# A change to a kernel

A Trainium2 kernel in raw Bass. Each change is traced through the code before it is run; then its result is given, and at the end why.

## The inputs

From the reference program:

~~~python
kernel_name = 'mk_adaln_d2_jaxref_r8_750dd2'
~~~

The reference program's inputs, by name, type and shape:

~~~text
L0_attn_x: float32 [16, 256, 128]
L0_attn_A: float32 [16]
L0_attn_W_b: float32 [16, 128]
L0_attn_b_b: float32 [16]
L0_attn_W_c: float32 [128, 16]
L0_attn_b_c: float32 [128]
L0_attn_D: float32 [128]
L0_attn_W_t: float32 [1, 128]
L0_attn_b_t: float32 [1]
L0_attn_W_o: float32 [128, 128]
L0_attn_b_o: float32 [128]
L0_ffn_gate_weight: float32 [8, 128]
L0_ffn_gate_up_proj: float32 [8, 256, 128]
L0_ffn_down_proj: float32 [8, 128, 128]
L0_ffn_similarity_matrix: float32 [8, 8]
L0_c: float32 [16, 128]
L0_wmod: float32 [128, 768]
L1_attn_w_q: float32 [128, 128]
L1_attn_w_k: float32 [128, 128]
L1_attn_w_v: float32 [128, 128]
L1_attn_w_o: float32 [128, 128]
L1_attn_rel_emb: float32 [65, 8]
L1_ffn_Wr1: float32 [128, 32]
L1_ffn_br1: float32 [32]
L1_ffn_Wr2: float32 [32, 8]
L1_ffn_br2: float32 [8]
L1_ffn_Ws1: float32 [128, 512]
L1_ffn_bs1: float32 [512]
L1_ffn_Ws2: float32 [512, 128]
L1_ffn_bs2: float32 [128]
L1_ffn_We1: float32 [8, 128, 512]
L1_ffn_be1: float32 [8, 512]
L1_ffn_We2: float32 [8, 512, 128]
L1_ffn_be2: float32 [8, 128]
L1_c: float32 [16, 128]
L1_wmod: float32 [128, 768]
~~~

## The kernel

This version passes the check below. Parts that the changes do not touch are left out, as marked.

~~~python
from contextlib import ExitStack
import concourse.bass as bass
from concourse import mybir
F32 = mybir.dt.float32
BF16 = mybir.dt.bfloat16
U32 = mybir.dt.uint32
ALU = mybir.AluOpType
ACT = mybir.ActivationFunctionType
AX = mybir.AxisListType.X
P = 128
B, S, D = 16, 256, 128
TOK = B * S
NT = TOK // P
CH = 512
NC = TOK // CH
TPC = CH // P
N = 16
H, HD = 16, 8
REL = 32
EPS = 1e-5
NEG = -1e18
# ... lines 22 to 25 left out
THRESHOLD = 0.7
RANK_AT = 0
# ... lines 28 to 36 stand in the diff
OB = I1 + I1 + KB1
GT = 256
UT = 4
NG = (2 * TOK + E * (GT - 1)) // GT
FULL = (NG - 1) // UT
# ... lines 42 to 44 left out
def build(nc, A, out):
    ctx = ExitStack()
    with ctx:
        def sb(name, shape, dt=F32):
            return ctx.enter_context(nc.sbuf_tensor("sb_" + name, shape, dt))
        def sem(name):
            return ctx.enter_context(nc.semaphore(name))
        bank = [ctx.enter_context(nc.psum_tensor(f"bank{i}", [P, 512], F32)) for i in range(8)]
# ... lines 53 to 57 left out
        identb = sb("identb", [P, P], BF16)
        ones = sb("ones", [P, P])
# ... lines 60 to 68 left out
        XN = sb("XN", [P, 2, TPC, D])
        epsc = sb("epsc", [P, 1])
        TMP = sb("TMP", [P, 2, CH])
        ARENA = 154 * 1024 // 4
        arena = sb("arena", [P, ARENA])
        class Region:
            def __init__(self, at=0):
                self.at = at
            def take(self, n, dt=F32):
                words = n if dt == F32 else (n + 1) // 2
                v = arena[:, self.at:self.at + words]
                self.at += words
                assert self.at <= ARENA, self.at * 4
                return v if dt == F32 else v.bitcast(BF16)
        R = Region()
# ... lines 84 to 86 left out
        R = Region(dense_base)
# ... lines 88 to 105 left out
        R = Region(dense_base)
# ... lines 107 to 126 left out
        R = Region(moe_base)
# ... lines 128 to 145 left out
        R = Region(moe_units)
# ... lines 147 to 152 left out
        R = Region(dense_base)
# ... lines 154 to 158 left out
        RT_2 = R.take(2 * CH).rearrange("p (s n) -> p s n", s=2)
        QR = R.take(2 * CH).rearrange("p (s n) -> p s n", s=2)
        KR = R.take(2 * CH).rearrange("p (s n) -> p s n", s=2)
        HI = R.take(4 * CH, BF16).rearrange("p (s w n) -> p s w n", s=2, w=2)
        LO = R.take(4 * CH, BF16).rearrange("p (s w n) -> p s w n", s=2, w=2)
# ... lines 164 to 177 stand in the diff
        rel0r = R.take(HD)
        rel0c = R.take(1)
# ... lines 180 to 194 stand in the diff
        CX = R.take(2 * CH).rearrange("p (s n) -> p s n", s=2)
        selp = R.take(NP * P).rearrange("p (c n) -> p c n", c=NP)
        woT1 = R.take(D)
        gD = scratch("gates", [4, B, D])
        qD = scratch("q_parts", [H, 3 * HD, TOK], BF16)
        kD = scratch("k_parts", [H, 3 * HD, TOK], BF16)
        vD = scratch("v_rows", [TOK, H * VW])
        cD = scratch("context", [H * VW, TOK])
        rD = scratch("context_rel", [P, TOK])
# ... lines 204 to 227 left out
        s_y = sem("s_y")
# ... lines 229 to 254 left out
        s_zero = sem("s_zero")
        s_din = sem("s_din")
        s_din7 = sem("s_din7")
# ... lines 258 to 264 stand in the diff
        s_bl = sem("s_bl")
        s_r1 = sem("s_r1")
        s_mx = sem("s_mx")
# ... lines 268 to 270 left out
        s_mr = sem("s_mr")
        s_r2 = sem("s_r2")
        s_ex = sem("s_ex")
        s_pv = sem("s_pv")
        s_pe = sem("s_pe")
        s_rl = sem("s_rl")
        s_re = sem("s_re")
        s_cst = [sem("s_cst0"), sem("s_cst1")]
        s_rst = sem("s_rst")
# ... lines 280 to 316 left out
        def wait(eng, s, v):
            if isinstance(v, int) and v <= 0:
                return
            eng.wait_ge(s, v)
        @block.sync
        def _(sp):
            n = [0]
            def const(dst, src):
                sp.dma_start(dst, src).then_inc(s_const, 16)
                n[0] += 1
            sp.dma_start(cT[:, :, :], A["cT"]).then_inc(s_cw, 16)
            sp.dma_start(wmod[:, :, :], A["wmod"]).then_inc(s_cw, 16)
            for c in range(NC):
                sp.dma_start(X[:, c * TPC:(c + 1) * TPC, :],
                             A["x"][c * CH:(c + 1) * CH, :].rearrange("(t p) d -> p t d", p=P)).then_inc(s_x[c], 16)
# ... lines 332 to 343 left out
            assert n[0] == 12
            half = NG * GT // 8
            for x in range(8):
                sp.dma_start(xsD[x * half:(x + 1) * half, :], A["padding"]).then_inc(s_pad, 16)
            for dst, src in ((relk[:, :, :], A["relk"]), (GTf[0:25, :], A["gt"]), (rel0r[:, :], A["rel0r"]),
# ... lines 349 to 356 stand in the diff
            sp.dma_start(GATE[:, :, :, :].rearrange("p g b f -> p (g b f)"),
                         gD[0:2].rearrange("g b f -> (g b f)").partition_broadcast(P)).then_inc(s_gld, 16)
            sp.wait_ge(s_yr, NC)
            for dst, src in ((gateT[:, :], A["gateT"]), (sim[:, :, :], A["sim"]), (iota[:, :], A["iota"])):
                sp.dma_start(dst, src).then_inc(s_wm[0], 16)
            def w0_load(e, k):
                sp.dma_start(W0[:, k, :], A["w0"][e]).then_inc(s_w[0][k], 16)
# ... lines 364 to 370 left out
            sp.dma_start(GATE[:, :, :, :].rearrange("p g b f -> p (g b f)"),
                         gD[2:4].rearrange("g b f -> (g b f)").partition_broadcast(P)).then_inc(s_gld, 16)
# ... lines 373 to 386 stand in the diff
                sp.wait_ge(s_v, c + 1)
                k = c % 2
                for w, dst, parts in ((0, qD, (HI, HI, LO)), (1, kD, (HI, LO, HI))):
                    for r, src in enumerate(parts):
                        sp.dma_start(dst[:, HD * r:HD * (r + 1), c * CH:(c + 1) * CH], src[:, k, w, :]
                                     ).then_inc(s_qst[k], 16)
                sp.dma_start(vD[c * CH:(c + 1) * CH, :].rearrange("(t p) n -> p t n", p=P),
# ... lines 394 to 411 stand in the diff
                    s, hb = w % 2, w // 2
# ... lines 413 to 440 stand in the diff
            sp.dma_start(DN[0:H * (NP - 1), :], values[:, HD, 0:part].rearrange("h (c t) -> c h t", c=NP - 1)
                         ).then_inc(s_din, 16)
            sp.dma_start(selp[:, :, :], A["selp"]).then_inc(s_wo, 16)
            sp.dma_start(woT1[:, :], A["woT1"]).then_inc(s_wo, 16)
            for k, (lo, hi) in enumerate(((0, 2 * CH), (2 * CH, part))):
                sp.dma_start(C1[:, lo:hi], values[:, 0:HD, lo:hi]).then_inc(s_cin[k], 16)
                sp.dma_start(R1[:, lo:hi], rD[:, lo:hi]).then_inc(s_cin[k], 16)
            store_values(NP - 1)
            for k in range(2):
                sp.wait_ge(s_cst[k], 16 * 8 * NP)
# ... lines 451 to 457 stand in the diff
                sp.dma_start(dst, src).then_inc(s_wm[1], 16)
            for dst, src in ((rowid[:, :, :], A["rowid"]), (steps[:, :, :], A["steps"]), (below[:, :], A["below"])):
                sp.dma_start(dst, src).then_inc(s_wm[1], 16)
            sp.wait_ge(s_yr, 2 * NC)
            sp.dma_start(W1S[:, :], A["w1s"]).then_inc(s_sw, 16)
            def load_tile(j, k):
# ... lines 464 to 466 left out
                sp.dma_start(W1[:, k, :], A["w1"][bass.ds(e, 1)].rearrange("o p n -> p (o n)")).then_inc(s_ew[k], 16)
# ... lines 468 to 481 left out
            for c in range(NC):
                for k in range(2):
                    at = k * TOK + c * CH
                    sp.dma_start(YG[k][:, c * TPC:(c + 1) * TPC, :],
                                 yD[at:at + CH, :].rearrange("(t p) d -> p t d", p=P)).then_inc(s_yl[c], 16)
# ... lines 487 to 492 left out
        def _(pool):
            nc.gpsimd.memset(WBpad[:, 0:112], 0.0)
            nc.gpsimd.memset(WBpad[:, 128:240], 0.0)
# ... lines 496 to 503 stand in the diff
                xs = X[:, c * TPC:(c + 1) * TPC, :].rearrange("p t f -> p (t f)")
                nc.gpsimd.tensor_tensor(xs, xs, TMP[:, c % 2, :], ALU.add).then_inc(s_yr, 1)
            for c in range(NC):
                residual(c, c)
            for c in range(NC):
# ... lines 509 to 517 left out
                nc.gpsimd.tensor_tensor(xs, xs, TMP[:, c % 2, :], ALU.add).then_inc(s_r0, 1)
            for c in range(NC):
                k = c % 2
                pool.wait_ge(s_rot, 5 * c + 2)
                wait(pool, s_lo, 2 * (c - 1))
# ... lines 523 to 565 left out
            for c in range(NC):
                pool.wait_ge(s_yl[c], 32)
                cs = slice(c * TPC, (c + 1) * TPC)
                nc.gpsimd.tensor_tensor(YG[1][:, cs, :], YG[1][:, cs, :],
                                        w2[:, cs].unsqueeze(2).to_broadcast([P, TPC, D]), ALU.mult).then_inc(s_y2, 1)
        @block.scalar
        def _(act):
            act.wait_ge(s_cw, 32)
            nc.scalar.activation(scT[:, :, :], cT[:, :, :], ACT.Silu).then_inc(s_cm, 1)
            def layer_norm(n, then=None):
                l, first = n // 2, 3 * (n % 2)
# ... lines 577 to 600 left out
            def moe0(i, first):
                for j in range(2 * NC):
                    u = i * 2 * NC + j
                    act.wait_ge(s_up[0], u + 1)
                    wait(act, s_hm, u - 1)
# ... lines 606 to 610 left out
            for c in range(NC):
                k = c % 2
                if c >= 2:
                    act.wait_ge(s_qst[k], 16 * 7 * (c // 2))
# ... lines 615 to 652 stand in the diff
                    wait(act, s_m1, c)
                    nc.scalar.activation(RT1[0:32, c % 2, :], bank[3 + c % 2][0:32, :], ACT.Relu, bias=br1[0:32, :]
# ... lines 655 to 665 left out
            for c in range(NC):
                wait(act, s_sdn, c - 1)
# ... lines 668 to 673 left out
            def hidden(j, k):
                wait(act, s_dn[1], j - 1)
# ... lines 676 to 687 left out
            for c in range(NC):
                act.wait_ge(s_yl[c], 32)
                for t in range(TPC):
                    T = c * TPC + t
# ... lines 692 to 694 left out
        def _(dve):
# ... lines 696 to 738 left out
            def normalise(n):
                dve.wait_ge(s_sd, n + 1)
                link(v.reciprocal(RSTD[:, :], SD[:, :]))
                for c in range(NC):
                    wait(dve, s_tr, n * NC + c - 1)
                    for t in range(TPC):
                        T = c * TPC + t
# ... lines 746 to 856 left out
            def accumulate(m, u, j, src):
                c = j % NC
                dve.wait_ge(s_dn[m], u + 1)
                wait(dve, s_acc[m], u - NC + 1 + (NC if m else 0))
                for t in range(TPC):
                    T = c * TPC + t
# ... lines 863 to 866 left out
            def step_weights(m, i, table, e0, n):
                wait(dve, s_acc[m], e0)
                ins = v.tensor_copy(wstep[:, 0:n, :], table)
                ins.then_inc(s_ws[m], 1)
            def moe0(i, last=False):
                step_weights(0, i, WD[:, bass.ds(2 * i, 2), :], i * 2 * NC, 2)
                dve.wait_ge(s_ws[0], i + 1)
                for j in range(2 * NC):
                    u = i * 2 * NC + j
                    dve.wait_ge(s_act[0], u + 1)
                    wait(dve, s_dn[0], u - 1)
# ... lines 878 to 888 left out
                statistics(c)
# ... lines 890 to 896 stand in the diff
            link(v.tensor_tensor(GTf[0:25, :], GTf[0:25, :], GTB[0:25, :], ALU.subtract))
            link(v.tensor_scalar(GTf[0:25, :], GTf[0:25, :], half_mask[0:25, :], None, ALU.mult))
            link(v.tensor_scalar(rel0c[0:25, :], half_mask[0:25, :], -1.0, 1.0, ALU.mult, ALU.add))
            v.scalar_tensor_tensor(out=GTB[0:25, :], in0=GTB[0:25, :], scalar=rel0c[0:25, :], in1=GTf[0:25, :],
# ... lines 901 to 907 left out
            for c in range(NC):
# ... lines 909 to 923 left out
                wait(dve, s_lo, 2 * (c - 1))
# ... lines 925 to 929 left out
                for t in range(TPC):
                    ins = v.tensor_tensor(VT[:, k, t, :].rearrange("p (h v) -> p h v", v=VW)[:, :, 0:HD],
                                          bank[4][:, t * D:(t + 1) * D].rearrange("p (h v) -> p h v", v=HD),
# ... lines 933 to 953 stand in the diff
                dve.wait_ge(s_tm, i + 1)
# ... lines 955 to 978 stand in the diff
                    dve.wait_ge(s_din7, 16)
                    v.reciprocal(DR7[0:H, :], DN7[0:H, :]).then_inc(s_dr, 1)
                if c < NC:
                    dve.wait_ge(s_cr, c + 1)
                    dve.wait_ge(s_db, c + 1)
                    wait(dve, s_y, NC + c - 1)
                    v.tensor_tensor(CX[:, c % 2, :], chunk(C1, c), bank[c % 2][:, :], ALU.mult).then_inc(s_cx, 1)
                if c:
                    dve.wait_ge(s_y, NC + c)
                    gated(c - 1, bank[6 + (c - 1) % 2][:, :].rearrange("p (b t f) -> p b t f", b=2, t=2), 0, NC)
                if c >= 2:
# ... lines 990 to 1008 left out
            v.tensor_copy(tot[:, :].unsqueeze(2), IN[:, :, NT - 1:NT]).then_inc(s_tot, 1)
# ... lines 1010 to 1046 left out
            def tile_in(j, k):
                dve.wait_ge(s_xp, j + 1)
                if not isinstance(j, int) or j >= UT:
                    dve.wait_ge(s_yo[k], 32 * (j // UT) if isinstance(j, int) else step[0] * 32 + (32 if k < step[1] else 0))
                v.tensor_copy(rid[:, k, :].unsqueeze(2), XR[:, k, :, D:RW])
                wait(dve, s_up[1], 2 * (j - 1))
                v.tensor_copy(XT[:, k % 2, :], bank[4 + k % 2][:, 0:GT]).then_inc(s_xt, 1)
            def results(j, k):
                dve.wait_ge(s_dn[1], j + 1)
                v.tensor_tensor(YS[:, k, :, :], bank[6 + k % 2][:, 0:GT].rearrange("p (r n) -> p r n", r=2),
                                W1[:, k, OB:OB + D].unsqueeze(1).to_broadcast([P, 2, D]), ALU.add).then_inc(s_ys, 1)
# ... lines 1058 to 1068 left out
            last = FULL * UT
# ... lines 1070 to 1082 left out
        def _(pe):
            mm = nc.tensor.matmul
# ... lines 1085 to 1087 left out
            for l in range(2):
                for m in range(6):
                    at = (l * 6 + m) * B
                    mm(bank[0][:, at:at + B], wmod[:, l, m * D:(m + 1) * D], scT[:, l, :], start=True, stop=True)
            for l in range(2):
                for g, m in ((0, 2), (1, 5)):
                    at = (2 * l + g) * D
# ... lines 1095 to 1111 left out
            mm(bank[5][:, 0:D], ones[0:1, :], crow[0:1, :], start=True, stop=True).then_inc(s_y0, 1)
# ... lines 1113 to 1120 left out
            for c in range(NC):
                pe.wait_ge(s_hs, c // 4 + 1)
                wait(pe, s_gt, c - 1)
                for t in range(TPC):
                    T = c * TPC + t
                    b = T // 2
                    dst = bank[6 + c % 2][:, t * D:(t + 1) * D]
                    at = (T % 2) * P
# ... lines 1129 to 1141 left out
            mm(bank[7][:, 0:E], ones[:, :], cnt[:, :], start=True, stop=True).then_inc(s_cnt, 1)
            def down0(u, j):
                k = (j // NC) % 2
                pe.wait_ge(s_hm, u + 1)
                wait(pe, s_acc[0], u - 1)
# ... lines 1147 to 1150 left out
            def moe0(i):
                for j in range(2 * NC):
# ... lines 1153 to 1156 left out
                    wait(pe, s_hm, u - 1)
# ... lines 1158 to 1168 left out
            for c in range(NC):
                pe.wait_ge(s_hT, 3 * NC)
                for w in range(4):
                    if c:
                        pe.wait_ge(s_rot, 5 * (c - 1) + w + 1)
                    mm(bank[w][:, :], Wqkv[:, w, :], chunk(hT, c), start=True, stop=True).then_inc(s_pj, 1)
                wait(pe, s_v, c)
                for t in range(TPC):
                    T = c * TPC + t
# ... lines 1178 to 1235 stand in the diff
                wait(pe, s_nm, i)
                for g in range(2):
# ... lines 1238 to 1313 stand in the diff
            pe.wait_ge(s_dr, 1)
            for c in range(NC + 1):
                if c < NC:
                    wait(pe, s_cx, c - 1)
                    if c < NC - 1:
                        rows = slice(0, H * (NP - 1))
                        ins = mm(bank[c % 2][:, :], selp[rows, c, :], DR[rows, :], start=True, stop=True)
                    else:
                        pe.wait_ge(s_dr, 2)
                        ins = mm(bank[c % 2][:, :], selp[0:H, 0, :], DR7[0:H, :], start=True, stop=True)
                    ins.then_inc(s_db, 1)
                if c:
# ... lines 1326 to 1331 stand in the diff
                    ins.then_inc(s_y, 1)
            def route(c):
                if 1 <= c <= NC:
                    pe.wait_ge(s_hT, 3 * NC + c)
                    wait(pe, s_relu, c - 2)
# ... lines 1337 to 1340 left out
                if c >= 2:
                    pe.wait_ge(s_relu, c - 1)
                    for t in range(TPC):
                        T = (c - 2) * TPC + t
# ... lines 1345 to 1351 left out
            for c in range(NC):
                if c >= 2:
                    pe.wait_ge(s_rows, 2 * (c - 1))
                for t in range(TPC):
                    T = c * TPC + t
# ... lines 1357 to 1366 left out
            for c in range(NC + 1):
# ... lines 1368 to 1377 left out
                if c:
                    pe.wait_ge(s_sact, c * KB1)
                    wait(pe, s_sout, c - 2)
# ... lines 1381 to 1386 left out
            def transpose_tile(j, k, arrived):
                pe.wait_ge(s_xr[k], arrived)
                wait(pe, s_xt, j - 1)
# ... lines 1390 to 1392 left out
            def up_tile(j, k, arrived):
                pe.wait_ge(s_xt, j + 1)
                pe.wait_ge(s_ew[k], arrived)
                for b in range(KB1):
                    if b % 2 == 0:
                        wait(pe, s_act[1], (j - 2) * KB1 + b + 2)
# ... lines 1399 to 1402 left out
            def down_tile(j, k):
                pe.wait_ge(s_act[1], (j + 1) * KB1)
                wait(pe, s_ys, j - 1)
                for r in range(2):
                    for b in range(KB1):
                        ins = mm(bank[6 + k % 2][:, r * D:(r + 1) * D], HMT[:, k % 2, b, r * P:(r + 1) * P],
                                 W1[:, k, I1 + b * D:I1 + (b + 1) * D], start=(b == 0), stop=(b == KB1 - 1),
                                 skip_group_check=True)
# ... lines 1411 to 1423 left out
            last = FULL * UT
# ... lines 1425 to 1431 left out
def constants():
# ... lines 1433 to 1436 left out
    token = (np.arange(NT)[None, :] * P + np.arange(P)[:, None]).astype(np.float32)
    k["rowid"] = np.stack([token, token + np.float32(TOK)], axis=1)
    count = np.arange(64, dtype=np.float32)
    k["steps"] = np.tile(np.stack([count, count * np.float32(GT)])[None], (P, 1, 1))
    k["padding"] = np.zeros((NG * GT // 8, RW), dtype=np.float32)
# ... lines 1442 to 1448 stand in the diff
        k["selp"][c, :, c] = np.eye(H, dtype=np.float32)[:, :, None]
    k["selp"] = k["selp"].reshape(NP * H, NP, H * HD)
    low = np.zeros((25, 1), np.float32)
# ... lines 1452 to 1524 left out
~~~

## The check

Each version is built for the chip and then run in the instruction-level simulator with its race detector on. The run must end, and the outputs must be finite and agree with the reference within bounds. A version can fail by a data race, a semaphore race, a deadlock, NaN or inf, wrong values, a read of memory that it has not written, or a refusal by the build. The simulator fills memory that was never written with NaN and refuses most reads of bytes that still belong to an earlier tile.

## Change 1, to the kernel above

~~~diff
--- before.py
+++ after.py
@@ -28,9 +28,11 @@
 NP = B // 2
 HS = 2 * H
 X0 = 160
-QB = X0 + P
-RING = 3
-RING2 = 5
+BQ = 2 * REL
+BG = 8
+PQ = S + P
+RING = 5
+BATCH = 3
 VW = HD + 1
 LOWEST = -3e38
 W1W = I1 + I1 + KB1 + D
@@ -164,14 +166,13 @@
         VT = R.take(2 * TPC * H * VW).rearrange("p (s t n) -> p s t n", s=2, t=TPC)
         before_attention = max(R.at, scan_end, moe0_end)
         R = Region(0)
-        BH = R.take(HS * QB, BF16).rearrange("p (h q) -> p h q", h=HS)
-        BL = R.take(HS * QB, BF16).rearrange("p (h q) -> p h q", h=HS)
-        PT1 = R.take(HS * P).rearrange("p (h q) -> p h q", h=HS)
-        PT0 = R.take(HS * S).rearrange("p (h q) -> p h q", h=HS)
-        early = R.at
-        assert early >= before_attention
-        QG = R.take(HS * S, BF16).rearrange("p (h q) -> p h q", h=HS)
-        KG = R.take(HS * S, BF16).rearrange("p (h q) -> p h q", h=HS)
+        BH = R.take(2 * HS * BQ, BF16).rearrange("p (m q) -> p m q", q=BQ)
+        BL = R.take(2 * HS * BQ, BF16).rearrange("p (m q) -> p m q", q=BQ)
+        PT = R.take(HS * PQ).rearrange("p (h q) -> p h q", h=HS)
+        VS = R.take(TPC * H * VW).rearrange("p (t h v) -> p t h v", t=TPC, h=H)
+        early = max(R.at, before_attention)
+        R = Region(early)
+        QG, KG = [[R.take(HS * S, BF16).rearrange("p (h q) -> p h q", h=HS) for _ in range(2)] for _ in range(2)]
         relk = R.take(X0 * HD).rearrange("p (x d) -> p x d", d=HD)
         GTf = R.take(X0 + P)
         GTB = R.take(X0 + P, BF16)
@@ -180,15 +181,13 @@
         MX0 = R.take(HS * 8).rearrange("p (h b) -> p h b", h=HS)
         MX1 = R.take(HS * 4).rearrange("p (h b) -> p h b", h=HS)
         NM = R.take(2 * 32, BF16).rearrange("p (c n) -> p c n", c=2)
-        VS = R.take(TPC * H * VW).rearrange("p (t h v) -> p t h v", t=TPC, h=H)
-        CTS = R.take(2 * CH).rearrange("p (s n) -> p s n", s=2)
-        RS = R.take(HS * 64).rearrange("p (h i) -> p h i", h=HS)
+        CTS = [TMP[:, 0, :], TMP[:, 1, :]] + [XN[:, k, :, :].rearrange("p t d -> p (t d)") for k in range(2)]
+        RS = R.take(2 * HS * REL).rearrange("p (m a) -> p m a", a=REL)
         half_mask = R.take(1)
         attn_end = R.at
-        R = Region(0)
+        R = Region(early)
         C1 = R.take(TOK)
         R1 = R.take(TOK)
-        R = Region(early)
         DN = R.take(CH)
         DR = R.take(CH)
         DN7, DR7 = R.take(CH), R.take(CH)
@@ -258,7 +257,7 @@
         s_cr = sem("s_cr")
         s_tab = sem("s_tab")
         s_tb = sem("s_tb")
-        s_in = sem("s_in")
+        s_in = [sem("s_in0"), sem("s_in1")]
         s_vin = sem("s_vin")
         s_gen = sem("s_gen")
         s_bh = sem("s_bh")
@@ -349,8 +348,9 @@
                              (rel0c[0:25, :], A["rel0c"]), (half_mask[0:25, :], A["lowrows"])):
                 sp.dma_start(dst, src).then_inc(s_tab, 16)
             sp.wait_ge(s_zero, 1)
-            sp.dma_start(QG[24:25, :, :], A["onesrow"]).then_inc(s_tab, 16)
-            sp.dma_start(KG[25:26, :, :], A["onesrow"]).then_inc(s_tab, 16)
+            for k in range(2):
+                sp.dma_start(QG[k][24:32, :, :], A["qrows"]).then_inc(s_tab, 16)
+                sp.dma_start(KG[k][24:32, :, :], A["krows"]).then_inc(s_tab, 16)
             sp.wait_ge(s_gg, 1)
             sp.dma_start(gD.rearrange("g b f -> b g f"), GG[:, :, :]).then_inc(s_gst, 16)
             sp.wait_ge(s_gst, 16)
@@ -373,14 +373,12 @@
             for dst, src in ((Wqkv[:, :, :], A["wqkv"]), (ropes[:, :, :], A["ropes"]), (rel0[:, :], A["rel0"]),
                              (relv[:, :], A["rel0r"])):
                 sp.dma_start(dst, src).then_inc(s_wp, 16)
-            def load_pair(i, first):
+            def load_pair(i, k):
                 at = i * CH
-                if not first:
-                    sp.wait_ge(s_r2, i * 24)
-                for dst, src in ((QG, qD), (KG, kD)):
+                for dst, src in ((QG[k], qD), (KG[k], kD)):
                     sp.dma_start(dst[0:3 * HD, :, :].rearrange("p (h s) q -> p h (s q)", h=H),
-                                 src[:, :, bass.ds(at, CH)].rearrange("h r t -> r h t")).then_inc(s_in, 16)
-                sp.dma_start(QG[25:26, :, :], A["zerorow"]).then_inc(s_in, 16)
+                                 src[:, :, bass.ds(at, CH)].rearrange("h r t -> r h t")).then_inc(s_in[k], 16)
+                sp.dma_start(QG[k][25:26, :, :], A["zerorow"]).then_inc(s_in[k], 16)
             for c in range(NC):
                 sp.wait_ge(s_hi, 2 * (c + 1))
                 sp.wait_ge(s_lo, 2 * (c + 1))
@@ -394,18 +392,17 @@
                              VT[:, k, :, :]).then_inc(s_qst[k], 16)
                 if c == 1:
                     sp.wait_ge(s_qst[0], 16 * 7)
-                    load_pair(0, True)
+                    load_pair(0, 0)
             for k in range(2):
                 sp.wait_ge(s_qst[k], 16 * 7 * NC // 2)
-            def load_values(i, first):
-                if not first:
-                    sp.wait_ge(s_pv, i * 4)
+            def load_values(i):
+                wait(sp, s_pv, i * 4)
                 sp.dma_start(VS[:, :, :, :].rearrange("p t h v -> p t (h v)"),
                              vD[bass.ds(i * CH, CH), :].rearrange("(t p) n -> p t n", p=P)).then_inc(s_vin, 16)
-            def move_maxima(i):
+            def move_maxima(i, k):
                 sp.wait_ge(s_nm, i + 1)
                 for g in range(2):
-                    sp.dma_start(QG[25:26, g * H:(g + 1) * H, :].rearrange("o h q -> o (h q)"),
+                    sp.dma_start(QG[k][25:26, g * H:(g + 1) * H, :].rearrange("o h q -> o (h q)"),
                                  NM[:, g, :]).then_inc(s_mr, 16)
             def store_values(i):
                 for w in range(4):
@@ -413,28 +410,37 @@
                     sp.wait_ge(s_pe, i * 4 + w + 1)
                     at = i * CH + s * S
                     for j in range(4):
-                        src = CTS[32 * j:32 * j + VW, w % 2, :].rearrange("v (g q) -> v g q", g=2)
+                        src = CTS[w][32 * j:32 * j + VW, :].rearrange("v (g q) -> v g q", g=2)
                         sp.dma_start(
                             cD.rearrange("(g j v) t -> j v g t", g=4, j=4)[j, :, 2 * hb:2 * hb + 2, bass.ds(at, S)],
                             src).then_inc(s_cst[w % 2], 16)
             def store_relative(i):
                 sp.wait_ge(s_re, i * 4 + 4)
                 for s in range(2):
-                    for j in range(4):
-                        sp.dma_start(
-                            rD.rearrange("(h d) t -> d h t", h=H)[:, :, bass.ds(i * CH + s * S + 64 * j, 64)],
-                            RS[32 * j:32 * j + HD, :, :].rearrange("d (h s) i -> d h s i", s=2)[:, :, s, :]
-                        ).then_inc(s_rst, 16)
-            load_values(0, True)
-            move_maxima(0)
-            with sp.Fori(1, NP) as i:
-                load_pair(i, False)
+                    for t in (1, 0):
+                        for j in range(4):
+                            at = i * CH + s * S + t * P + 32 * j
+                            sp.dma_start(
+                                rD.rearrange("(h d) t -> d h t", h=H)[:, :, bass.ds(at, REL)],
+                                RS[32 * j:32 * j + HD, :, :].rearrange("d (h s t) a -> d h s t a", s=2, t=2)
+                                [:, :, s, t, :]).then_inc(s_rst, 16)
+            def pair_moves(i, k, last=False):
+                if not last:
+                    sp.wait_ge(s_r2, i * 24)
+                    load_pair(i + 1, 1 - k)
+                move_maxima(i, k)
+                store_relative(i - 1)
                 store_values(i - 1)
-                load_values(i, False)
-                move_maxima(i)
-                store_relative(i - 1)
+                load_values(i)
+            load_values(0)
+            load_pair(1, 1)
+            move_maxima(0, 0)
+            with sp.Fori(1, NP - 2, 2) as i:
+                pair_moves(i, 1)
+                pair_moves(i + 1, 0)
+            pair_moves(NP - 1, 1, last=True)
             sp.wait_ge(s_r2, 24 * NP)
-            for s, k in ((s_cst[0], 16 * 8), (s_cst[1], 16 * 8), (s_rst, 16 * 8)):
+            for s, k in ((s_cst[0], 16 * 8), (s_cst[1], 16 * 8), (s_rst, 16 * 16)):
                 sp.wait_ge(s, k * (NP - 1))
             part = (NP - 1) * CH
             values = cD.rearrange("(h v) t -> h v t", v=VW)
@@ -451,7 +457,7 @@
             sp.dma_start(DN7[0:H, :], values[:, HD, part:TOK]).then_inc(s_din7, 16)
             sp.dma_start(chunk(C1, NP - 1), values[:, 0:HD, part:TOK]).then_inc(s_cin[2], 16)
             store_relative(NP - 1)
-            sp.wait_ge(s_rst, 16 * 8 * NP)
+            sp.wait_ge(s_rst, 16 * 16 * NP)
             sp.dma_start(chunk(R1, NP - 1), chunk(rD, NP - 1)).then_inc(s_cin[2], 16)
             for dst, src in ((Wr1[:, :], A["wr1"]), (Wr2[0:33, :], A["wr2"]), (br1[0:32, :], A["br1"]),
                              (iota[:, :], A["iota"])):
@@ -496,8 +502,10 @@
             nc.gpsimd.memset(WTpad[:, 0:112], 0.0)
             nc.gpsimd.memset(WTpad[:, 128:240], 0.0)
             nc.gpsimd.memset(ones[:, :], 1.0).then_inc(s_set, 1)
-            nc.gpsimd.memset(QG[:, :, :].bitcast(F32), 0.0)
-            nc.gpsimd.memset(KG[:, :, :].bitcast(F32), 0.0).then_inc(s_zero, 1)
+            nc.gpsimd.memset(QG[0][:, :, :].bitcast(F32), 0.0)
+            nc.gpsimd.memset(KG[0][:, :, :].bitcast(F32), 0.0)
+            nc.gpsimd.memset(QG[1][:, :, :].bitcast(F32), 0.0)
+            nc.gpsimd.memset(KG[1][:, :, :].bitcast(F32), 0.0).then_inc(s_zero, 1)
             nc.gpsimd.memset(ACC[:, :, :], 0.0).then_inc(s_zero, 1)
             def residual(c, u):
                 pool.wait_ge(s_gt, u + 1)
@@ -615,38 +623,39 @@
                 for w, src in ((0, QR), (1, KR)):
                     act.wait_ge(s_rot, 5 * c + 5) if w else act.wait_ge(s_qr, c + 1)
                     nc.scalar.copy(HI[:, k, w, :], src[:, k, :]).then_inc(s_hi, 1)
-            def bias_high(i, banks=range(18)):
-                if not isinstance(i, int) and banks[0] == 0:
-                    act.wait_ge(s_r2, i * 24)
-                for g in banks:
-                    act.wait_ge(s_gen, i * 18 + g + 1)
-                    at = g * 16
-                    nc.scalar.copy(BH[:, :, at:at + 16].rearrange("p h q -> p q h"),
-                                   bank[g % RING][:, :].rearrange("p (q h) -> p q h", h=HS)).then_inc(s_bh, 1)
+            def bias_high(i):
+                for g in range(BG):
+                    act.wait_ge(s_gen, i * BG + g + 1)
+                    nc.scalar.copy(BH[:, :, 8 * g:8 * g + 8],
+                                   bank[g % RING][:, :].rearrange("p (m x) -> p m x", x=8)).then_inc(s_bh, 1)
+            def relative_out(i):
+                for w in range(4):
+                    act.wait_ge(s_rl, i * 4 + w + 1)
+                    if w == 0:
+                        wait(act, s_rst, i * 16 * 16)
+                    nc.scalar.copy(RS[:, :, 8 * w:8 * w + 8],
+                                   bank[5 + w % 2][:, :].rearrange("p (m x) -> p m x", x=8)).then_inc(s_re, 1)
+            def values_out(i):
+                for w in range(4):
+                    act.wait_ge(s_pv, i * 4 + w + 1)
+                    wait(act, s_cst[w % 2], 16 * 8 * i)
+                    nc.scalar.copy(CTS[w], bank[4 - w % 2][:, :]).then_inc(s_pe, 1)
             def exponentials(i):
                 for r in range(24):
                     act.wait_ge(s_r2, i * 24 + r + 1)
-                    dst = PT0[:, 2 * r:2 * r + 2, :] if r < 16 else PT1[:, 4 * (r - 16):4 * (r - 16) + 4, :]
+                    dst = PT[:, 2 * r:2 * r + 2, 0:S] if r < 16 else PT[:, 4 * (r - 16):4 * (r - 16) + 4, S:PQ]
                     q = S if r < 16 else P
-                    nc.scalar.activation(dst, bank[r % RING2][:, :].rearrange("p (h q) -> p h q", q=q),
+                    nc.scalar.activation(dst, bank[r % RING][:, :].rearrange("p (h q) -> p h q", q=q),
                                          ACT.Exp).then_inc(s_ex, 1)
-            def values_out(i, units=range(4)):
-                for w in units:
-                    act.wait_ge(s_pv, i * 4 + w + 1)
-                    v = 16 * 4 * (2 * i + w // 2)
-                    wait(act, s_cst[w % 2], v)
-                    nc.scalar.copy(CTS[:, w % 2, :], bank[4 - w % 2][:, :]).then_inc(s_pe, 1)
             bias_high(0)
             exponentials(0)
             with act.Fori(1, NP) as i:
-                values_out(i - 1, (0, 1))
-                bias_high(i, range(0, 8))
-                values_out(i - 1, (2,))
-                bias_high(i, range(8, 14))
-                values_out(i - 1, (3,))
-                bias_high(i, range(14, 18))
+                bias_high(i)
+                relative_out(i - 1)
+                values_out(i - 1)
                 exponentials(i)
             values_out(NP - 1)
+            relative_out(NP - 1)
             def relu(c):
                 if c >= 0:
                     act.wait_ge(s_rh, c + 1)
@@ -890,7 +899,7 @@
             dve.wait_ge(s_zero, 2)
             moe0(0)
             link(v.memset(GTB[:, :], 0.0))
-            dve.wait_ge(s_tab, 16 * 7)
+            dve.wait_ge(s_tab, 16 * 9)
             v.tensor_tensor(relk[:, :, :], relk[:, :, :], rel0r[:, :].unsqueeze(1).to_broadcast([P, X0, HD]), ALU.subtract)
             link(v.tensor_scalar(GTf[0:25, :], GTf[0:25, :], rel0c[0:25, :], None, ALU.subtract))
             link(v.tensor_copy(GTB[0:25, :], GTf[0:25, :]))
@@ -933,21 +942,18 @@
                                           relv[:, :].unsqueeze(1).to_broadcast([P, H, HD]), ALU.add)
                 ins.then_inc(s_v, 1)
             def bias_low(i):
-                for g in range(18):
-                    dve.wait_ge(s_bh, i * 18 + g + 1)
-                    at = g * 16
-                    v.tensor_tensor(BL[:, :, at:at + 16].rearrange("p h q -> p q h"),
-                                    bank[g % RING][:, :].rearrange("p (q h) -> p q h", h=HS),
-                                    BH[:, :, at:at + 16].rearrange("p h q -> p q h"), ALU.subtract).then_inc(s_bl, 1)
-            def maxima(i, relative=False):
+                for g in range(BG):
+                    dve.wait_ge(s_bh, i * BG + g + 1)
+                    at = slice(8 * g, 8 * g + 8)
+                    v.tensor_tensor(BL[:, :, at], bank[g % RING][:, :].rearrange("p (m x) -> p m x", x=8),
+                                    BH[:, :, at], ALU.subtract).then_inc(s_bl, 1)
+            def maxima(i):
                 for r in range(24):
                     dve.wait_ge(s_r1, i * 24 + r + 1)
                     dst = MX0[:, 2 * r:2 * r + 2, :] if r < 16 else MX1[:, 4 * (r - 16):4 * (r - 16) + 4, :]
                     v.tensor_reduce(dst.rearrange("p h b -> p (h b)"),
                                     bank[r % RING][:, :].rearrange("p (b c) -> p b c", c=32), AX, ALU.max,
                                     apply_transpose=True).then_inc(s_mx, 1)
-                    if relative and r in (2, 13):
-                        relative_out(i - 1, (r // 8,))
                 dve.wait_ge(s_mx, (i + 1) * 24)
                 v.tensor_tensor(MX0[:, :, 4:8], MX0[:, :, 4:8], MX1[:, :, :], ALU.max).then_inc(s_mc, 1)
             def row_maxima(i):
@@ -955,24 +961,15 @@
                 wait(dve, s_mr, i * 32)
                 v.tensor_reduce(NM[:, :, :], bank[7][:, 0:2 * P].rearrange("p (h g c) -> p h c g", h=2, g=4),
                                 AX, ALU.max, negate=True).then_inc(s_nm, 1)
-            def relative_out(i, units=range(4)):
-                for w in units:
-                    dve.wait_ge(s_rl, i * 4 + w + 1)
-                    if w == 0:
-                        wait(dve, s_rst, i * 16 * 8)
-                    v.tensor_copy(RS[:, :, 16 * w:16 * w + 16].rearrange("p h i -> p i h"),
-                                  bank[5 + w % 2][:, :].rearrange("p (i h) -> p i h", h=HS)).then_inc(s_re, 1)
             bias_low(0)
             maxima(0)
             row_maxima(0)
             with dve.Fori(1, NP) as i:
                 bias_low(i)
-                maxima(i, relative=True)
+                maxima(i)
                 row_maxima(i)
-                relative_out(i - 1, (2, 3))
             dve.wait_ge(s_din, 16)
             v.reciprocal(DR[0:H * (NP - 1), :], DN[0:H * (NP - 1), :]).then_inc(s_dr, 1)
-            relative_out(NP - 1)
             dve.wait_ge(s_gld, 32)
             for c in range(NC + 1):
                 if c == NC - 3:
@@ -1178,58 +1175,67 @@
                     ins = mm(bank[4][:, t * D:(t + 1) * D], hT[:, T * P:(T + 1) * P], Wqkv[:, 4, :],
                              start=True, stop=True)
                 ins.then_inc(s_pj, 1)
-            def relative_scores(i, banks):
-                for g in banks:
-                    if g < RING:
-                        if not isinstance(i, int):
-                            pe.wait_ge(s_ex, (i - 1) * 24 + 21 + g + 1)
+            def relative_scores(i, k):
+                for g in range(BG):
+                    if g < 3:
+                        if not isinstance(i, int) or i:
+                            pe.wait_ge(s_ex, (i - 1) * 24 + 21 + g)
+                    elif g < RING:
+                        if not isinstance(i, int) or i:
+                            pe.wait_ge(s_ex, i * 24 if g == 3 else i * 24 - 4)
                     else:
-                        pe.wait_ge(s_bl, i * 18 + g - RING + 1)
-                    for x in range(16):
-                        q = g * 16 + x
-                        local = q if q < X0 else q - X0
-                        col = q if q < X0 else q - X0 + P
-                        ins = mm(bank[g % RING][:, x * HS:(x + 1) * HS], GTB[:, X0 - local:X0 - local + P],
-                                 QG[:, :, col], start=True, stop=True)
+                        pe.wait_ge(s_bl, i * BG + g - RING + 1)
+                    out = bank[g % RING][:, :].rearrange("p (m x) -> p m x", x=8)
+                    for x in range(8):
+                        kind, q = g // 4, g % 4 * 8 + x
+                        for b in range(4):
+                            at = 32 * (b + kind) + q
+                            if at < P:
+                                queries = QG[k][:, :, :].rearrange("p h (t q) -> p h t q", q=P)[:, :, :, at]
+                            else:
+                                queries = QG[k][:, :, at].unsqueeze(2).to_broadcast([P, HS, 2])
+                            first = X0 - 32 * kind - q
+                            ins = mm(out[32 * b:32 * b + 32, :, x], GTB[:, first:first + 32], queries,
+                                     start=True, stop=True, skip_group_check=True)
                     ins.then_inc(s_gen, 1)
-            def scores(i, rnd, banks=range(24)):
-                done = s_r1 if rnd == 1 else s_r2
-                ring = RING if rnd == 1 else RING2
+            def scores(i, rnd, k, banks):
                 for r in banks:
-                    if r < RING:
-                        if rnd == 1:
-                            pe.wait_ge(s_bl, i * 18 + 15 + r + 1)
+                    if rnd == 1:
+                        if r < RING:
+                            pe.wait_ge(s_bl, i * BG + (RING + r if r < 3 else r) + 1)
                         else:
-                            pe.wait_ge(s_mx, i * 24 + 21 + r + 1)
-                    elif r < ring:
+                            pe.wait_ge(s_mx, i * 24 + r - RING + 1)
+                    elif r in (3, 4):
                         wait(pe, s_pe, 4 * i)
-                    else:
-                        pe.wait_ge(s_mx if rnd == 1 else s_ex, i * 24 + r - ring + 1)
-                    if r == 0 and rnd == 1:
-                        pe.wait_ge(s_bl, i * 18 + 18)
-                    dst = bank[r % ring]
+                    elif r >= RING:
+                        pe.wait_ge(s_ex, i * 24 + r - RING + 1)
+                    dst = bank[r % RING]
                     if r < 16:
-                        d3 = dst[:, :].rearrange("p (h q) -> p h q", q=S)
                         for x in range(2):
                             h = 2 * r + x
-                            mm(d3[:, x, :], KG[:, h, 0:P], QG[:, h, :], start=(x == 0), stop=False,
+                            mm(dst[:, x * S:(x + 1) * S], KG[k][:, h, 0:P], QG[k][:, h, :], start=(x == 0), stop=False,
                                skip_group_check=True)
-                        ins = mm(d3[:, :, 0:X0], identb[:, :], BH[:, 2 * r:2 * r + 2, 0:X0], start=False,
-                                 stop=rnd == 1, skip_group_check=True)
-                        if rnd == 2:
-                            ins = mm(d3[:, :, 0:X0], identb[:, :], BL[:, 2 * r:2 * r + 2, 0:X0], start=False,
-                                     stop=True, skip_group_check=True)
                     else:
                         h0 = 4 * (r - 16)
                         for x in range(4):
-                            mm(dst[:, x * P:(x + 1) * P], KG[:, h0 + x, P:S], QG[:, h0 + x, P:S], start=(x == 0),
-                               stop=False, skip_group_check=True)
-                        d4 = dst[:, :].rearrange("p (h q) -> p h q", q=P)
-                        ins = mm(d4, identb[:, :], BH[:, h0:h0 + 4, X0:QB], start=False, stop=rnd == 1,
-                                 skip_group_check=True)
-                        if rnd == 2:
-                            ins = mm(d4, identb[:, :], BL[:, h0:h0 + 4, X0:QB], start=False, stop=True,
-                                     skip_group_check=True)
+                            mm(dst[:, x * P:(x + 1) * P], KG[k][:, h0 + x, P:S], QG[k][:, h0 + x, P:S],
+                               start=(x == 0), stop=False, skip_group_check=True)
+                pe.wait_ge(s_bh if rnd == 1 else s_bl, (i + 1) * BG)
+                for r in banks:
+                    add_bias(r, BH, rnd == 1, s_r1)
+                    if rnd == 2:
+                        add_bias(r, BL, True, s_r2)
+            def add_bias(r, part, last, done):
+                t = 0 if r < 16 else 1
+                n, q = (2, S) if t == 0 else (4, P)
+                h0 = 2 * r if t == 0 else 4 * (r - 16)
+                dst = bank[r % RING][:, :].rearrange("p (h q) -> p h q", q=q)
+                src = part[:, :, :].rearrange("p (h t) q -> p h t q", t=2)[:, h0:h0 + n, t, :]
+                for b in range(4):
+                    w = min(BQ, q - 32 * b)
+                    ins = mm(dst[32 * b:32 * b + 32, :, 32 * b:32 * b + w], identb[:, 32 * b:32 * b + 32],
+                             src[:, :, 0:w], start=False, stop=last, skip_group_check=True)
+                if last:
                     ins.then_inc(done, 1)
             def transpose_maxima(i):
                 pe.wait_ge(s_mc, i + 1)
@@ -1238,76 +1244,77 @@
                     ins = nc.tensor.transpose(bank[7][:, g * P:(g + 1) * P],
                                               MX0[:, g * H:(g + 1) * H, :].rearrange("p h b -> p (h b)"), ident[:, :])
                 ins.then_inc(s_tm, 1)
-            def weighted_values(i, halves=range(8)):
+            def weighted_values(i, halves=range(8), after=None):
                 if halves[0] == 0:
                     pe.wait_ge(s_vin, (i + 1) * 16)
+                    pe.wait_ge(s_ex, (i + 1) * 24)
                 for half in halves:
                     w, g = half // 2, half % 2
                     s, hb = w % 2, w // 2
-                    if half in (0, 2):
-                        pe.wait_ge(s_ex, i * 24 + (20 if half == 0 else 24))
                     if g == 0:
                         pe.wait_ge(s_pe, i * 4 + w - 1 if w >= 2 else i * 4)
+                        if after is not None and w < 2:
+                            pe.wait_ge(s_mx, after * 24 + (24 if w else 20))
                     for j in range(4):
                         h = 4 * (2 * hb + g) + j
                         mm(bank[4 - w % 2][32 * j:32 * j + VW, g * S:(g + 1) * S], VS[:, 2 * s, h, :],
-                           PT0[:, 2 * h + s, :], start=True, stop=False, skip_group_check=True)
+                           PT[:, 2 * h + s, 0:S], start=True, stop=False, skip_group_check=True)
                     for j in range(4):
                         h = 4 * (2 * hb + g) + j
                         ins = mm(bank[4 - w % 2][32 * j:32 * j + VW, g * S + P:(g + 1) * S],
-                                 VS[:, 2 * s + 1, h, :], PT1[:, 2 * h + s, :], start=False, stop=True,
+                                 VS[:, 2 * s + 1, h, :], PT[:, 2 * h + s, S:PQ], start=False, stop=True,
                                  skip_group_check=True)
                     if g:
                         ins.then_inc(s_pv, 1)
             def weighted_relative(i, parts=range(8)):
+                both = PT[:, :, :].rearrange("p h (t q) -> p h t q", q=P)[:, :, 0:3:2, :]
+                if parts[0] == 0:
+                    pe.wait_ge(s_ex, (i + 1) * 24)
                 for part in parts:
                     w = part // 2
                     if part % 2 == 0:
                         pe.wait_ge(s_re, i * 4 + w - 1 if w >= 2 else i * 4)
-                    for x in range(8 * (part % 2), 8 * (part % 2) + 8):
-                        a = 16 * w + x
+                    out = bank[5 + w % 2][:, :].rearrange("p (h t x) -> p h t x", t=2, x=8)
+                    for x in range(4 * (part % 2), 4 * (part % 2) + 4):
+                        a = 8 * w + x
                         for j in range(4):
-                            q = 64 * j + a
-                            dst = bank[5 + w % 2][32 * j:32 * j + HD, x * HS:(x + 1) * HS]
-                            if q < P:
-                                ins = mm(dst, relk[:, q, :], PT0[:, :, q], start=True, stop=True,
+                            q = 32 * j + a
+                            rows = out[32 * j:32 * j + HD, :, :, x]
+                            ins = mm(rows, relk[:, q, :], both[:, :, :, q], start=True, stop=q >= REL - 1,
+                                     skip_group_check=True)
+                            if q < REL - 1:
+                                ins = mm(rows[:, :, 1], relk[:, P + q, :], PT[:, :, P + q], start=False, stop=True,
                                          skip_group_check=True)
-                            else:
-                                near = q < P + REL - 1
-                                ins = mm(dst, relk[:, q - P, :], PT1[:, :, q - P], start=True, stop=not near,
-                                         skip_group_check=True)
-                                if near:
-                                    ins = mm(dst, relk[:, q, :], PT0[:, :, q], start=False, stop=True,
-                                             skip_group_check=True)
                     if part % 2:
                         ins.then_inc(s_rl, 1)
-            pe.wait_ge(s_tab, 16 * 7)
+            def pair(i, k):
+                pe.wait_ge(s_in[k], (i + 2 - k) * 24)
+                relative_scores(i, k)
+                for part in range(8):
+                    weighted_relative(i - 1, (part,))
+                    scores(i, 1, k, range(BATCH * part, BATCH * part + BATCH))
+                weighted_values(i - 1, range(3), after=i)
+                transpose_maxima(i)
+                weighted_values(i - 1, range(3, 8), after=i)
+                pe.wait_ge(s_mr, (i + 1) * 32)
+                for part in range(8):
+                    scores(i, 2, k, range(BATCH * part, BATCH * part + BATCH))
+            pe.wait_ge(s_tab, 16 * 9)
             pe.wait_ge(s_tb, 1)
             pe.wait_ge(s_rot, 5 * NC)
             pe.wait_ge(s_v, NC)
-            pe.wait_ge(s_in, 16 * 3)
-            relative_scores(0, range(18))
-            scores(0, 1)
+            pe.wait_ge(s_in[0], 16 * 3)
+            relative_scores(0, 0)
+            for part in range(8):
+                scores(0, 1, 0, range(BATCH * part, BATCH * part + BATCH))
             transpose_maxima(0)
             pe.wait_ge(s_mr, 32)
-            scores(0, 2)
-            with pe.Fori(1, NP) as i:
-                weighted_values(i - 1, range(4))
-                pe.wait_ge(s_in, (i + 1) * 16 * 3)
-                for half, banks in ((4, (0, 4)), (5, (4, 7)), (6, (7, 10)), (7, (10, 13))):
-                    relative_scores(i, range(*banks))
-                    weighted_values(i - 1, (half,))
-                relative_scores(i, range(13, 16))
-                weighted_relative(i - 1, (0,))
-                relative_scores(i, range(16, 18))
-                weighted_relative(i - 1, (1,))
-                for part in range(2, 6):
-                    scores(i, 1, range(6 * part - 12, 6 * part - 6))
-                    weighted_relative(i - 1, (part,))
-                transpose_maxima(i)
-                weighted_relative(i - 1, (6, 7))
-                pe.wait_ge(s_mr, (i + 1) * 32)
-                scores(i, 2)
+            for part in range(8):
+                scores(0, 2, 0, range(BATCH * part, BATCH * part + BATCH))
+            with pe.Fori(1, NP - 2, 2) as i:
+                pair(i, 1)
+                pair(i + 1, 0)
+            pair(NP - 1, 1)
             weighted_values(NP - 1)
             weighted_relative(NP - 1)
             pe.wait_ge(s_wo, 32)
@@ -1326,6 +1333,8 @@
                     k = (c - 1) % 2
                     pe.wait_ge(s_cx, c)
                     wait(pe, s_gt, NC + c - 2)
+                    if c == 1:
+                        pe.wait_ge(s_re, 4 * NP)
                     for t in range(TPC):
                         ins = mm(bank[6 + k][:, t * D:(t + 1) * D], CX[:, k, t * P:(t + 1) * P], woT1[:, :],
                                  start=True, stop=True)
@@ -1442,7 +1451,13 @@
     k["padding"][:, D] = 2 * TOK + np.arange(NG * GT // 8)
     k["blockmask"] = np.repeat(np.eye(8, dtype=np.float32), N, axis=0)
     k["iota"] = np.tile(np.arange(E, dtype=np.float32), (P, 1))
-    k["onesrow"] = np.ones((1, HS, S), dtype=np.uint16) * np.uint16(0x3F80)
+    rows = np.zeros((2, 8, HS, 8, 32), dtype=np.float32)
+    rows[0, 0] = rows[1, 1] = 1
+    for r, m in enumerate((0, 1, 2, 4, 5, 6)):
+        rows[0, 2 + r, :, m] = 1
+        rows[1, 2 + r, :, m + 1:4 if m < 4 else 8] = NEG
+    rows = (rows.view(np.uint32) >> np.uint32(16)).astype(np.uint16).reshape(2, 8, HS, S)
+    k["qrows"], k["krows"] = rows
     k["zerorow"] = np.zeros((1, HS, S), dtype=np.uint16)
     k["selp"] = np.zeros((NP, H, NP, H, HD), dtype=np.float32)
     for c in range(NP):
~~~

### Trace

1. The hunks, in order.
   - Constants: `QB`, `RING2` go; `BQ`=64, `BG`=8, `PQ`=384, `RING`=5, `BATCH`=3.
   - Arena: BH/BL are 64x64, PT merges PT0/PT1, and VS moves low. QG/KG are doubled, CTS aliases TMP and XN, RS is reshaped, and C1/R1 move to `early`.
   - Semaphores: `s_in` splits in two; `s_tab` goes to 9 transfers.
   - SP: qrows/krows loads, double-buffered pair loads, 16 stores per `store_relative`, loop by two.
   - Pool: two more memsets.
   - ACT: 8 bias copies, takes over `relative_out`, four CTS slots.
   - DVE: 8 bias subtractions, loses `relative_out`.
   - PE: blocked bias, batches of 3, new order, new `s_re` wait at the output projection.
   - Constants: mask rows.

2. Is the mask algebra right? Row 24 is 1 in Q and 0 in K; row 25 is 1 in K. Rows 26..31 give NEG from query block m to key blocks m+1..3, or to m+1..7 in the upper half. The diagonal block keeps GTB's bias. Key 32b+kl against query 32(b+kind)+q reads column X0-32·kind-q+kl, the old column X0-d. Distances above 63-31=32 have no bias, in line with the table cut at REL. At b=3, kind=1, `at` is 128..159, and the broadcast fills t=1 with a value that `w=min(64, 128-96)=32` never uses. GTB is zero from row 25, so the extra ones add nothing. Values agree.

3. PSUM bits. Scores' x=0 matmul starts the whole bank, later ones use start=False, and the bias pieces land on quadrant 32b with bits set. Per the Trainium skill's PSUM page, start clears bits and not data, so the strided start=True writes of `relative_scores` keep each other's columns. In `weighted_relative` the near term follows its start=True partner directly in the same quadrant and columns. For q=30 there is a near term; for q=31 none, and stop is set. This closes. The gen matmul's output is [32,64] and its moving operand [128,32,2]; both have 64 elements, and whether the builder wants equal ranks is not printed.

4. Ring waits. Gen g=0,1,2 wait `s_ex` (i-1)·24+21,22,23, matching r=20,21,22. g=3 waits i·24 (r=23), and g=4 waits i·24-4 (r=19). g=5..7 wait `s_bl` 1..3. Round 1 r=0..4 wait `s_bl` counts 6,7,8,4,5, the last gen use of each bank. Batch [6,7,8] needs `s_mx` 2..4, which come from r≤3, already issued. Round 2 r=3,4 wait `s_pe` 4i; r=0..2 follow `s_mc`, hence all maxima. `weighted_values` takes bank 4 after mx 20 (r=19) and bank 3 after mx 24 (r=23). All close.

5. BH lost its `s_r2` wait. Does ACT overwrite it early? `exponentials(i-1)` ends on `s_r2` = 24i before `bias_high(i)`, and BL follows through `s_bh`. Closed.

6. Pair buffers. Loads add 48 per use. pair(1,1) waits 48, pair(2,0) waits 96, pair(3,1) 96, pair(7,1) 192. `load_pair(i+1, 1-k)` follows `s_r2` 24i, the last read of that buffer. The loop's trips 1, 3, 5 cover 1..6, then 7. `s_tab` is 5+4=9 transfers. QG/KG[1] are zeroed before the same `s_zero` increment that SP waits on.

7. Deadlock? In pair i, PE's `weighted_relative(i-1)` needs ACT `relative_out(i-1)`, which follows `bias_high(i)`, fed by gens already issued. It waits `s_rst` 256(i-1), stores made in `pair_moves(i-1)`. Each store set is 2·2·4=16 transfers, 256 counts. `values_out(i-1)` needs `s_cst` 128(i-1), also from the previous pair's moves. `move_maxima(i)` precedes the stores on SP and depends only on round 1. No cycle.

8. Space. BH 2048 + BL 2048 + PT 12288 + VS 576 = 16960 words. From `early`: 16384+1280+288+144+9+256+128+32+2048+1 = 20570. With `early`=16960 the total is 37530 of 39424 words. `before_attention` comes from left-out lines, so the sum cannot be completed; the limit is early ≤ 18854.

9. C1/R1 now occupy QG[0] and QG[1]; DN through selp fill KG[0], and woT1 the start of KG[1]. They are loaded after `s_r2` 24·NP, the last reads. PT, VS, relk and RS stay clear. Closed.

10. CTS aliases. `CTS = [TMP[:, 0, :], TMP[:, 1, :]] + [XN...]`. Who else touches TMP near the end? Pool's residual adds `TMP[:, c % 2, :]` after `s_gt`, and the output projection's `gated(c - 1, ...)` on DVE feeds it (PE paces itself with `s_gt`, NC + c - 2). gated's body is left out, but its product must be in TMP for that add.

11. Is gated(0)'s write to TMP[:,0,:] ordered after the store that reads CTS[0] for pair 7? The store is `store_values(NP - 1)`: it waits `s_pe` 29, then issues DMAs counted on `s_cst[0]`. Their completion is awaited only by SP, `sp.wait_ge(s_cst[k], 16 * 8 * NP)`, which gates DN7, the last C1 chunk and everything after.

12. gated(0) runs at DVE trip c=1, after `s_y` NC+1. That comes from PE after `s_cx` 1 and the new `s_re` 4·NP. `s_cx` 1 needs `s_db` (DR, from `s_din`) and `s_cr` 1. The loads of C1 chunks 0 and 1 and of DN are issued before `store_values(NP - 1)`; the producer of `s_cr` is not printed. `s_re` 4·NP proves that ACT finished `values_out(7)`, so CTS was written; it does not prove that the DMA finished reading it. `relative_out(7)` waits `s_rst` 7·256, which belongs to pair 6.

13. DVE's first printed wait that implies pair 7's stores is `s_din7`, at c = NC-3 = 5, after gated(0)..gated(3). So gated(0) overwrites TMP slot 0 and gated(1) slot 1 with no printed order against the DMAs reading CTS[0] and CTS[1]. Before the change CTS had its own arena space. The DMA page says that only the full completion count proves a transfer done. On the clock the stores probably finish first, since `weighted_relative(7)` lies between, but that is timing and not order.

14. XN slots: the next normalise waits `s_sd`, which needs statistics of chunk 7, downstream of `s_din7` and so of all `s_cst`. Ordered. The first write of CTS, at pair 0, follows the earlier residual and transposes through the QKV chain.

15. Weighing: arithmetic, rings and counters hold. The unordered pair is the pair-7 store from TMP against gated(0)/gated(1), and the new `s_re` wait covers only the writer. A race detector that follows order rather than time should report it. Remaining doubts are a hidden wait inside gated and the unseen arena base. The forecast is a data race.

Verdict before the run: it fails with a data race (chance of passing: 35 in 100).

### Result

The version failed with a data race.

~~~text
RaceCondition: Single-core race (core 0)
WRITE(sb_TMP) without proper synchronization with prior op READ(sb_TMP) that updates s_cst0 to 912, but this WRITE only waited on s_cst0 >= 896. The prior op is SDMA packets on HWDGE queue of SP (qSPDynamicHW) engines 0,1,2,3,4,5,6,7,8 (#392 on engine 0).
Prior Instruction I-673 :  SP DMACopy wait:S[s_pe]>=29 out=[dt.float32@context_set+3584:[[4096, 9], [147456, 2], [1, 256]]] in=[dt.float32@sb_TMP_set:[[1024, 9], [256, 2], [1, 256]]] queue=qSPDynamicHW mode=Copy oob_is_err=True cce_op=AluOpType.bypass single_packet=False ant_dge_precooked=True  update:S[s_cst0]+=16
Current Instruction I-3792 : DVE TensorTensor wait:S[s_y]>=9 out=[dt.float32@sb_TMP_set:[[1024, 128], [1, 256]]] in=[dt.float32@bank6_set:[[512, 128], [1, 256]], dt.float32@sb_GATE_set:[[4096, 128], [0, 2], [1, 128]]] op=AluOpType.mult 
~~~

## Trying a fix

Steps 11 to 13 found it: DMA I-673 reads sb_TMP as CTS[0] and brings s_cst0 to 912, while DVE write I-3792, after s_y>=9, has only 896. Slot 1 has the same slip. A repair supplies DVE the full count 1024 of each semaphore.

~~~diff
--- before.py
+++ after.py
@@ -983,4 +983,6 @@
                 if c:
                     dve.wait_ge(s_y, NC + c)
+                    if c <= 2:
+                        dve.wait_ge(s_cst[c - 1], 16 * 8 * NP)
                     gated(c - 1, bank[6 + (c - 1) % 2][:, :].rearrange("p (b t f) -> p b t f", b=2, t=2), 0, NC)
                 if c >= 2:
~~~

Each pair adds 128 to either s_cst, so 1024 covers all eight pairs, and the two waits stand before the writes of gated(0) and gated(1). Both also precede later DVE work on XN. No cycle appears: SP issues the last stores after s_pe 32, which needs nothing from this DVE loop. The remaining risk is a second fault hidden behind this one, likely in the moved C1 and R1 space against later regions whose lines are left out. Chance of passing: 77 in 100.

The patched version passed the check.

The patch cures the fault: each of the two waits demands the full count of the stores that read its TMP slot, which the run accepts. The run did not test slot 1 alone, and the patched version was not run on a chip. It gives up the overlap of the first two `gated` writes with those stores. By the printed code, both waits could also stand on PE beside `pe.wait_ge(s_re, 4 * NP)`; that form was not run. The forecast's hidden second fault did not appear.

## Why change 1 failed

The full count of its completion semaphore proves to a compute engine that a DMA's read of a buffer is over, and here DVE, the engine that writes next, did not have that count, by its own wait or through a chain of waits; the message names the missing count, and the Trainium skill's DMA page adds that only the full count shows the data landed. Before the change CTS had its own arena space. On a chip, not run, a slow store could send gated products to `cD` as context.

The trace in hindsight. Steps 10 to 13 decided it and hold. One clause of step 7 is false: `move_maxima(i)` does not depend only on round 1, because PE issues `weighted_relative(i - 1, ...)` and `weighted_values(i - 1, range(3), after=i)` before `transpose_maxima(i)`, so it also needs the first units of `relative_out(i - 1)` and the values load of pair i-1. Those rest on moves of the pair before, so the step's finding of no cycle stands.

Step 10 guessed that `gated` writes TMP, its body being left out; the message shows that write. Step 13's remark that the stores "probably finish first" is timing and stays unmeasured. That step also named `gated(1)` against CTS[1]; the message shows slot 0, and the patched version orders both slots.

Step 8's open arena sum and step 3's doubt about operand ranks are settled for build and simulator by the patched version. Step 14's claim that `s_din7` orders the last XN stores leans on unseen lines and was not tested apart, because the two added waits also count the pair-7 stores from CTS[2] and CTS[3].

To carry over. When a DMA staging buffer is moved onto storage that a later phase reuses, check that the first new write is ordered, by the writer's own wait or through a chain of waits, after the full completion count of the last DMA reading it; a wait on the engine that filled the buffer does not cover that read.
